# A change to a kernel

A Trainium2 kernel in Tile for eight cores. Each change is traced through the code before it is run; then its result is given, and at the end why.

## The inputs

From the reference program:

~~~python
kernel_name = 'mk_cond_seq_d2_seqx_r4_0ddc69'
~~~

The reference program's inputs, by name, type and shape, before any split over the cores:

~~~text
x: bfloat16 [4, 512, 256]
cond_1024: bfloat16 [4, 256]
L0_cond_ln1_w: bfloat16 [256]
L0_cond_ln1_b: bfloat16 [256]
L0_cond_ln2_w: bfloat16 [256]
L0_cond_ln2_b: bfloat16 [256]
L0_cond_wq: bfloat16 [256, 256]
L0_cond_bq: bfloat16 [256]
L0_cond_wk: bfloat16 [256, 256]
L0_cond_bk: bfloat16 [256]
L0_cond_wv: bfloat16 [256, 256]
L0_cond_bv: bfloat16 [256]
L0_cond_wo: bfloat16 [256, 256]
L0_cond_bo: bfloat16 [256]
L0_cond_wt_attn: bfloat16 [256, 512]
L0_cond_bt_attn: bfloat16 [512]
L0_cond_wt_ffn: bfloat16 [256, 512]
L0_cond_bt_ffn: bfloat16 [512]
L0_cond_w1: bfloat16 [256, 1024]
L0_cond_b1: bfloat16 [1024]
L0_cond_w2: bfloat16 [1024, 256]
L0_cond_b2: bfloat16 [256]
L1_cond_Wm: bfloat16 [256, 1536]
L1_cond_bm: bfloat16 [1536]
L1_cond_Lam_re: bfloat16 [64]
L1_cond_Lam_im: bfloat16 [64]
L1_cond_B_re: bfloat16 [64, 256]
L1_cond_B_im: bfloat16 [64, 256]
L1_cond_C_re: bfloat16 [256, 64]
L1_cond_C_im: bfloat16 [256, 64]
L1_cond_D_diag: bfloat16 [256]
L1_cond_log_step: bfloat16 [64]
L1_cond_Wc: bfloat16 [256, 512]
L1_cond_bc: bfloat16 [512]
L1_cond_W1: bfloat16 [256, 1024]
L1_cond_b1: bfloat16 [1024]
L1_cond_W2: bfloat16 [1024, 256]
L1_cond_b2: bfloat16 [256]
~~~

## The kernel

This version passes the check below.

~~~python
import contextlib
import ml_dtypes
import numpy as np
from concourse import bass, mybir
F32 = mybir.dt.float32
BF = mybir.dt.bfloat16
I32 = mybir.dt.int32
AF = mybir.ActivationFunctionType
ALU = mybir.AluOpType
AX = mybir.AxisListType
ENG = mybir.EngineType
EPS = 1e-5
MAGIC = 12582912.0
TWO_PI = float(2 * np.pi * (1 - 1e-6))
def input_shard_spec():
    return {
        "x": (("core_a", "core_b"), None, None),
        "cond_1024": (("core_a", "core_b"), None),
    }
def _consts():
    c = np.zeros((128, 450), np.float32)
    c[:, 0:128] = np.eye(128)
    for p in range(128):
        c[p, 128 + (p + 64) % 128] = 1.0
    c[0, 256:384] = 1.0
    for h in range(2):
        c[:, 384 + 32 * h:400 + 32 * h] = np.arange(1, 17)
        c[:, 400 + 32 * h:416 + 32 * h] = 16 * np.arange(16) + 256 * h
    c[0:64, 448] = 1.0
    c[64:, 448] = -1.0
    c[:, 449] = 1.0
    return c.astype(ml_dtypes.bfloat16)
def _selector():
    c = np.zeros((8, 2, 4, 128), np.float32)
    for r in range(8):
        c[r, r // 4, r % 4, :] = 1.0
    return c.reshape(8, 1024).astype(ml_dtypes.bfloat16)
def kernel(tc, ins, outs):
    nc = tc.nc
    out = outs[0]
    V, S, G, P = nc.vector, nc.scalar, nc.gpsimd, nc.tensor
    with contextlib.ExitStack() as es:
        sb = es.enter_context(tc.tile_pool(name="sb", bufs=1))
        wk2 = es.enter_context(tc.tile_pool(name="wk2", bufs=2))
        wk4 = es.enter_context(tc.tile_pool(name="wk4", bufs=4))
        PS = bass.MemoryType.PSUM
        pp = es.enter_context(tc.tile_pool(name="pp", bufs=1, space=PS))
        wkp9 = es.enter_context(tc.tile_pool(name="wkp9", bufs=9))
        es.enter_context(tc.manual_schedule())
        def T(name, shape, dtype=F32):
            return sb.tile(shape, dtype, name=name)
        def wview(key):
            return ins[key][:, :].rearrange("(t p) n -> p t n", p=128)
        def rview(key, lo=0, n=None):
            r = ins[key][:] if n is None else ins[key][lo:lo + n]
            return r.rearrange("(o n) -> o n", o=1)
        def chunks(key, lo=0, n=None):
            r = ins[key][:] if n is None else ins[key][lo:lo + n]
            return r.rearrange("(t p) -> t p", p=128)
        cst = T("cst", [128, 450], BF)
        ident = cst[:, 0:128]
        swp = cst[:, 128:256]
        e0 = cst[:, 256:384]
        sg = cst[:, 448:449]
        RC1 = T("RC1", [128, 128], BF)
        RC2 = T("RC2", [128, 128], BF)
        BP = T("BP", [128, 1280], BF)
        SEL = T("SEL", [128, 2, 512], BF)
        BC = T("BC", [128, 2, 128], BF)
        wqp = T("wqp", [128, 2, 16, 32], BF)
        wkp = T("wkp", [128, 2, 16, 32], BF)
        RC0 = T("RC0", [8, 128], BF)
        bS = [pp.tile([128, 512], F32, name=f"bS{i}") for i in range(3)]
        bT = [pp.tile([128, 512], F32, name=f"bT{i}") for i in range(4)]
        bA = pp.tile([128, 512], F32, name="bA")
        QM = T("QM", [128, 4, 2, 256], BF)
        Ms = T("Ms", [128, 8, 128], BF)
        Vau = T("Vau", [128, 4, 16, 17], BF)
        ones1 = T("ones1", [1, 1], BF)
        mhalf = T("mhalf", [128, 2])
        mone = T("mone", [128, 1])
        ebase = T("ebase", [128, 1])
        hsel = T("hsel", [128, 2])
        V.memset(wqp[:], 0.0)
        V.memset(ones1[:], 1.0)
        V.memset(RC1[:], 0.0)
        V.memset(RC1[32:36, :].rearrange("p (j d) -> p j d", d=32)[:, :, 16:17], 1.0)
        V.memset(mhalf[:], -0.5)
        V.memset(RC2[:], 0.0)
        V.memset(wkp[:], 0.0)
        V.memset(ebase[:], float(np.e))
        V.memset(mone[:], -1.0)
        V.memset(hsel[:, 0:1], 0.0)
        V.memset(hsel[:, 1:2], 1.0)
        V.memset(BC[:], 0.0)
        V.memset(BP[:], 0.0)
        x_sb = T("x_sb", [128, 4, 256], BF)
        cond_r = T("cond_r", [1, 256], BF)
        R3 = T("R3", [3, 64], BF)
        wta = T("wta", [128, 2, 512], BF)
        wk_s = T("wk_s", [128, 2, 256], BF)
        wq_s = T("wq_s", [128, 2, 256], BF)
        wv_s = T("wv_s", [128, 2, 256], BF)
        wo_s = T("wo_s", [128, 2, 256], BF)
        wtf = T("wtf", [128, 2, 512], BF)
        Wm_s = T("Wm_s", [128, 2, 1536], BF)
        Wc_s = T("Wc_s", [128, 2, 512], BF)
        w1_s = T("w1_s", [128, 2, 1024], BF)
        w2_s = T("w2_s", [128, 8, 256], BF)
        W1_s = T("W1_s", [128, 2, 1024], BF)
        W2_s = T("W2_s", [128, 8, 256], BF)
        Bst = T("Bst", [128, 256], BF)
        Cst = T("Cst", [128, 2, 3, 64], BF)
        B2_r = T("B2_r", [1, 256], BF)
        cdram = nc.inline_tensor(_consts(), name="cst_tab")
        sdram = nc.inline_tensor(_selector(), name="sel_tab")
        D = nc.sync.dma_start
        Dg = G.dma_start
        def padded(t):
            return t.rearrange("p (j d) -> p j d", d=32)[:, :, 0:16]
        D(out=x_sb[:], in_=ins["x"][0].rearrange("(t p) d -> p t d", p=128))
        S.dma_start(out=cond_r[:], in_=ins["cond_1024"][:, :])
        D(out=cst[:], in_=cdram[:, :])
        D(out=wta[:], in_=wview("L0_cond_wt_attn"))
        Dg(out=RC0[0:4, :], in_=chunks("L0_cond_bt_attn"))
        Dg(out=RC0[4:6, :], in_=chunks("L0_cond_ln1_w"))
        Dg(out=RC0[6:8, :], in_=chunks("L0_cond_ln1_b"))
        for i, key in enumerate(("L1_cond_log_step", "L1_cond_Lam_im", "L1_cond_Lam_re")):
            D(out=R3[i:i + 1, :], in_=rview(key))
        D(out=wk_s[:], in_=wview("L0_cond_wk"))
        D(out=wq_s[:], in_=wview("L0_cond_wq"))
        D(out=padded(RC1[0:4, :]), in_=ins["L0_cond_bq"][:].rearrange("(g j d) -> g j d", g=4, j=4))
        D(out=padded(RC1[32:36, :]), in_=ins["L0_cond_bk"][:].rearrange("(g j d) -> g j d", g=4, j=4))
        D(out=BP[0:1, 0:256], in_=rview("L0_cond_bv"))
        D(out=wv_s[:], in_=wview("L0_cond_wv"))
        D(out=wtf[:], in_=wview("L0_cond_wt_ffn"))
        D(out=Wm_s[:], in_=wview("L1_cond_Wm"))
        D(out=Wc_s[:], in_=wview("L1_cond_Wc"))
        D(out=RC2[18:20, :], in_=chunks("L0_cond_ln2_w"))
        D(out=RC2[20:22, :], in_=chunks("L0_cond_ln2_b"))
        D(out=RC2[22:24, :], in_=chunks("L1_cond_D_diag"))
        D(out=BP[0:1, 768:1024], in_=rview("L1_cond_bm", 1280, 256))
        D(out=W2_s[:], in_=wview("L1_cond_W2"))
        D(out=B2_r[:], in_=rview("L1_cond_b2"))
        D(out=Bst[0:64, :], in_=ins["L1_cond_B_re"][:, :])
        D(out=Bst[64:128, :], in_=ins["L1_cond_B_im"][:, :])
        D(out=Cst[:, :, 0, :], in_=wview("L1_cond_C_re"))
        D(out=Cst[:, :, 1, :], in_=wview("L1_cond_C_im"))
        D(out=wo_s[:], in_=wview("L0_cond_wo"))
        D(out=BP[0:1, 256:512], in_=rview("L0_cond_bo"))
        D(out=w1_s[:], in_=wview("L0_cond_w1"))
        D(out=w2_s[:], in_=wview("L0_cond_w2"))
        D(out=BP[0:1, 512:768], in_=rview("L0_cond_b2"))
        D(out=W1_s[:], in_=wview("L1_cond_W1"))
        D(out=BC[0:8, 1, :], in_=chunks("L1_cond_b1"))
        half_v = V.partition_id() & 1
        G.memset(Ms[:], 0.0)
        half_g = G.partition_id() & 1
        slot = V.partition_id() & 6
        hm = T("hm", [128, 1])
        rv = T("rv", [128, 8, 2])
        evs = [T(f"ev{q}", [128, 8, 256], BF) for q in range(2)]
        yo = [T(f"yo{q}", [128, 256], BF) for q in range(2)]
        cc = es.enter_context(tc.collective(replica_groups=[list(range(8))], shared_outs=[rv[:], evs[0][:], evs[1][:]], sems=3))
        def gts(o, a, s1, op0, s2=None, op1=None, eng=None):
            eng = eng or G
            if op1 is None:
                eng.tensor_scalar(out=o, in0=a, scalar1=s1, scalar2=None, op0=op0)
            else:
                eng.tensor_scalar(out=o, in0=a, scalar1=s1, scalar2=s2, op0=op0, op1=op1)
        def gtt(o, a, b, op, eng=None):
            (eng or G).tensor_tensor(out=o, in0=a, in1=b, op=op)
        mv1 = T("mv1", [128, 4, 2])
        rs1 = T("rs1", [128, 4])
        ve1 = T("ve1", [128, 4])
        xh = T("xh", [128, 4, 256], BF)
        tT = T("tT", [128, 2], BF)
        r0 = T("r0", [128, 8])
        r1 = T("r1", [128, 36])
        wz = wqp[:].rearrange("p a b c -> p (a b c)")
        def warmup(n):
            for _ in range(n):
                P.matmul(bS[2][:], wz[:, 0:128], wz[:, 0:512], start=True, stop=True)
        S.preload_act_table_set("trig_and_small")
        warmup(5)
        half_pe = P.partition_id() & 1
        for c in range(2):
            P.matmul(bA[:, c:c + 1], cond_r[0:1, c * 128:(c + 1) * 128], ones1[:], start=True, stop=True)
        S.copy(tT[:], bA[:, 0:2])
        warmup(2)
        for b in range(2):
            sts = []
            for t in (2 * b, 2 * b + 1):
                st = wk4.tile([128, 6], F32, name="st")
                V.bn_stats(out=st[:], in_=x_sb[:, t, :])
                sts.append(st)
            for t in (2 * b, 2 * b + 1):
                V.bn_aggr(out=mv1[:, t, :], in_=sts[t % 2][:])
            gts(ve1[:, 2 * b:2 * b + 2], mv1[:, 2 * b:2 * b + 2, 1], EPS, ALU.add, eng=V)
            gtt(rs1[:, 2 * b:2 * b + 2], ve1[:, 2 * b:2 * b + 2], mhalf[:, 0:2], ALU.pow)
        c1p = bT[0]
        for i in range(4):
            for k in range(2):
                P.matmul(c1p[:, i:i + 1], wta[:, k, i * 128:(i + 1) * 128], tT[:, k:k + 1], start=(k == 0), stop=(k == 1))
        P.matmul(bT[2][:, 0:8], RC0[:], cst[0:8, 0:8], start=True, stop=True)
        S.copy(r0[:], bT[2][:, 0:8])
        lam = T("lam", [128, 3])
        for o in (0, 64):
            P.matmul(bT[1][o:o + 64, 0:3], R3[:], cst[0:3, 0:3], start=True, stop=True)
        S.copy(lam[:], bT[1][:, 0:3])
        warmup(1)
        tTb = T("tTb", [128, 2, 128], BF)
        md1 = T("md1", [128, 4])
        m1 = T("m1", [128, 4])
        tmp1 = T("tmp1", [128, 2])
        bq4 = T("bq4", [128, 4])
        bkc = r1[:, 32:36]
        dtc = T("dtc", [128, 1])
        th = T("th", [128, 1])
        ph = T("ph", [128, 2, 32])
        phr = T("phr", [128, 2, 32])
        E = T("E", [128, 2, 32])
        cs1 = E[:, :, 0]
        lr, li = lam[:, 2:3], lam[:, 1:2]
        lrc = T("lrc", [128, 1])
        it1 = T("it1", [128, 256])
        gtt(dtc[:], ebase[:], lam[:, 0:1], ALU.pow)
        gts(th[:], li, dtc[:], ALU.mult, float(1.0 / (2 * np.pi)), ALU.mult)
        gts(ph[:, 1, :], cst[:, bass.ds(half_g * 32 + 384, 32)], th[:], ALU.mult)
        gts(ph[:, 0, :], ph[:, 1, :], 0.25, ALU.add)
        gts(phr[:], ph[:], MAGIC, ALU.add, MAGIC, ALU.subtract)
        gtt(ph[:], ph[:], phr[:], ALU.subtract)
        xnT = T("xnT", [128, 2, 512], BF)
        tps_ = [bS[b][:].rearrange("p (d q) -> p d q", d=2) for b in range(2)]
        def xhat(b):
            for t in (2 * b, 2 * b + 1):
                V.tensor_scalar(out=xh[:, t, :], in0=x_sb[:, t, :], scalar1=mv1[:, t, 0:1], scalar2=rs1[:, t:t + 1],
                                op0=ALU.subtract, op1=ALU.mult)
                for d in range(2):
                    P.matmul(tps_[b][:, d, (t % 2) * 128:(t % 2 + 1) * 128], xh[:, t, d * 128:(d + 1) * 128], ident, start=True, stop=True)
        def xn_ev(b):
            cs_ = slice(b * 256, b * 256 + 256)
            S.activation(xnT[:, 0, cs_], tps_[b][:, 0, :], AF.Identity, scale=m1[:, 0:1], bias=m1[:, 2:3])
            V.tensor_scalar(out=xnT[:, 1, cs_], in0=tps_[b][:, 1, :], scalar1=m1[:, 1:2], scalar2=m1[:, 3:4], op0=ALU.mult, op1=ALU.add)
        warmup(1)
        S.copy(wkp[:, :, :, 0:16], wk_s[:].rearrange("p t (h d) -> p t h d", d=16))
        V.tensor_tensor(out=md1[:], in0=c1p[:, 0:4], in1=r0[:, 0:4], op=ALU.add)
        V.scalar_tensor_tensor(out=m1[:, 0:2], in0=md1[:, 2:4], scalar=1.0, in1=r0[:, 4:6], op0=ALU.add, op1=ALU.mult)
        V.scalar_tensor_tensor(out=tmp1[:], in0=md1[:, 2:4], scalar=1.0, in1=r0[:, 6:8], op0=ALU.add, op1=ALU.mult)
        V.tensor_tensor(out=m1[:, 2:4], in0=tmp1[:], in1=md1[:, 0:2], op=ALU.add)
        xhat(0)
        P.matmul(bT[3][:, 0:36], RC1[:], cst[:, 0:36], start=True, stop=True)
        P.matmul(bS[2][:], ident, x_sb[:, 0:2, :].rearrange("p a b -> p (a b)"), start=True, stop=True)
        xhat(1)
        S.copy(wqp[:, :, :, 0:16], wq_s[:].rearrange("p t (h d) -> p t h d", d=16))
        xn_ev(0)
        S.copy(r1[:], bT[3][:, 0:36])
        gts(bq4[:], r1[:, 0:4], 0.25, ALU.mult)
        G.memset(Vau[:, :, :, 16:17], 1.0)
        xn_ev(1)
        for _ in range(2):
            P.matmul(bS[2][:], ident, x_sb[:, 0:2, :].rearrange("p a b -> p (a b)"), start=True, stop=True)
        G.memset(QM[:], 0.0)
        G.memset(SEL[:], 0.0)
        Dg(out=RC2[0:4, :], in_=chunks("L0_cond_bt_ffn"))
        Dg(out=RC2[4:14, :], in_=chunks("L1_cond_bm", 0, 1280))
        Dg(out=RC2[14:18, :], in_=chunks("L1_cond_bc"))
        D(out=SEL[0:8, :, :].rearrange("p a b -> p (a b)"), in_=sdram[:, :])
        D(out=BC[0:8, 0, :], in_=chunks("L0_cond_b1"))
        QT = T("QT", [128, 4, 256], BF)
        KA = T("KA", [128, 4, 512], BF)
        QA = T("QA", [128, 8, 128], BF)
        def kproj(g, bank):
            for k in range(2):
                P.matmul(bank[:], wkp[:, k, 4 * g:4 * g + 4, :].rearrange("p h d -> p (h d)"), xnT[:, k, :], start=(k == 0), stop=(k == 1))
        def qproj(g, bank):
            for k in range(2):
                P.matmul(bank[:, 0:256], wqp[:, k, 4 * g:4 * g + 4, :].rearrange("p h d -> p (h d)"),
                         xnT[:, k, bass.ds(half_pe * 256, 256)], start=(k == 0), stop=(k == 1))
        def k_ev(g, bank):
            S.activation(KA[:, g, :], bank[:], AF.Identity, bias=bkc[:, g:g + 1])
        def q_ev(g, bank):
            V.tensor_scalar(out=QT[:, g, :], in0=bank[:, 0:256], scalar1=0.25, scalar2=bq4[:, g:g + 1], op0=ALU.mult, op1=ALU.add)
        def q_mask(g):
            for i in range(2):
                p = slice(32 * (i + 1), 32 * (i + 2))
                G.tensor_copy(out=QM[p, g, i, :], in_=QT[p, g, :])
        def vproj(tt, bank):
            vp = bank[:].rearrange("p (i n) -> p i n", i=2)
            for i in range(2):
                t = 2 * tt + i
                P.matmul(vp[:, i, :], e0, BP[:, 0:256], start=True, stop=False)
                for k in range(2):
                    P.matmul(vp[:, i, :], xnT[:, k, t * 128:(t + 1) * 128], wv_s[:, k, :], start=False, stop=(k == 1))
        def v_ev(tt, bank):
            S.copy(Vau[:, 2 * tt:2 * tt + 2, :, 0:16], bank[:].rearrange("p (t h d) -> p t h d", t=2, d=16))
        def smm(u, j, full=False):
            if u > 7:
                return
            qt, g = u // 4, u % 4
            sbk = bS[(4 * u + j) % 3]
            if full:
                P.matmul(sbk[:], QM[:, g, j - 1, qt * 128:(qt + 1) * 128], KA[:, g, :], start=True, stop=True)
            else:
                p = slice(32 * j, 32 * j + 32)
                P.matmul(sbk[:], QT[p, g, qt * 128:(qt + 1) * 128], KA[p, g, :], start=True, stop=True)
        def smax(u, j):
            if u > 7:
                return
            V.tensor_reduce(out=Ms[:, u, 32 * j + 16:32 * j + 17], in_=bS[(4 * u + j) % 3][:], axis=AX.X, op=ALU.max, negate=True)
        def aug(u):
            qt, g = u // 4, u % 4
            qa = bT[1][:, 0:128]
            P.matmul(qa, ident, QT[:, g, qt * 128:(qt + 1) * 128], start=True, stop=False)
            P.matmul(qa, Ms[:, u, :], ident, start=False, stop=True)
            S.copy(QA[:, u, :], qa)
        def sc_mm(u, js):
            g = u % 4
            for k in range(4):
                for j in js:
                    p = slice(32 * j, 32 * j + 32)
                    P.matmul(bT[j][:, k * 128:(k + 1) * 128], KA[p, g, k * 128:(k + 1) * 128], QA[p, u, :], start=True, stop=True)
        def sc_exp(u, js):
            for j in js:
                PT = wkp9.tile([128, 4, 128], BF, name="PT")
                S.activation(PT[:], bT[j][:].rearrange("p (k q) -> p k q", k=4), AF.Exp)
                pts[(u, j)] = PT
        pts = {}
        A = bA[:, 0:272].rearrange("p (h d) -> p h d", d=17)
        def av(u, js):
            g = u % 4
            for j in js:
                h = 4 * g + j
                PT = pts.pop((u, j))
                for k in range(4):
                    P.matmul(A[:, h, :], PT[:, k, :], Vau[:, k, h, :], start=(k == 0), stop=(k == 3))
        def fill(n):
            for _ in range(n):
                P.matmul(bA[:, 320:512], ident, KA[:, 0, 0:192], start=True, stop=True)
        md = T("md", [128, 18])
        q1 = T("q1", [128, 18])
        m2 = T("m2", [128, 4])
        m4 = T("m4", [128, 4])
        diagG = T("diagG", [128, 2, 128], BF)
        diagD = T("diagD", [128, 2, 128], BF)
        CS = T("CS", [128, 2, 256])
        Crp = T("Crp", [128, 2, 256], BF)
        rc = T("rc", [128, 1])
        BT = T("BT", [128, 2, 256], BF)
        Wc1 = T("Wc1", [128, 256], BF)
        Wc2 = T("Wc2", [128, 256], BF)
        W2g = T("W2g", [128, 8, 256], BF)
        zl = T("zl", [128, 256])
        Pl = T("Pl", [128, 2, 256], BF)
        uT = T("uT", [128, 2, 256], BF)
        Y = [bS[2][:, 0:256], bS[1][:, 0:256]]
        def ln_a(Yt):
            st = wk4.tile([128, 6], F32, name="st")
            V.bn_stats(out=st[:], in_=Yt)
            mv = wk4.tile([128, 2], F32, name="mv")
            V.bn_aggr(out=mv[:], in_=st[:])
            ve = wk4.tile([128, 1], F32, name="ve")
            gts(ve[:], mv[:, 1:2], EPS, ALU.add, eng=V)
            rs = wk4.tile([128, 1], F32, name="rs")
            gtt(rs[:], ve[:], mhalf[:, 0:1], ALU.pow)
            return mv, rs
        def ln_b(Yt, mr):
            xa = wk2.tile([128, 256], BF, name="xa")
            V.tensor_scalar(out=xa[:], in0=Yt, scalar1=mr[0][:, 0:1], scalar2=mr[1][:], op0=ALU.subtract, op1=ALU.mult)
            return xa
        def tr_mm(xa, bank):
            tp = bank[:, 0:256].rearrange("p (d q) -> p d q", d=2)
            for d in range(2):
                P.matmul(tp[:, d, :], xa[:, d * 128:(d + 1) * 128], ident, start=True, stop=True)
            return tp
        def tr_ev(tp, dst, scale, bias, act):
            for d in range(2):
                if act and d == 1:
                    S.activation(dst[:, d, :], tp[:, d, :], AF.Identity, scale=scale[:, d:d + 1], bias=bias[:, d:d + 1])
                else:
                    V.tensor_scalar(out=dst[:, d, :], in0=tp[:, d, :], scalar1=scale[:, d:d + 1], scalar2=bias[:, d:d + 1],
                                    op0=ALU.mult, op1=ALU.add)
        def ffn_pre(lay, q, bank, warm=0):
            for i in range(warm):
                P.matmul(bank[:], ident, KA[:, 0, :], start=True, stop=True)
            P.matmul(bank[:], BC[:, lay, :], SEL[:, q, :], start=True, stop=True)
            return bank[:].rearrange("p (a b) -> p a b", a=4)
        def ffn_up(F, hn, w1, q):
            for i in range(4):
                f = 4 * q + i
                for k in range(2):
                    P.matmul(F[:, i, :], w1[:, k, f * 128:(f + 1) * 128], hn[:, k, :], start=False, stop=(k == 1), skip_group_check=True)
        def gelu(hT, F, q, func):
            S.activation(hT[:, q], F, func)
        def ffn_dn(hT, q, w2, bcol, Yt):
            if q == 0:
                P.matmul(Yt, e0, BP[:, bcol:bcol + 256], start=False, stop=False, skip_group_check=True)
            for i in range(4):
                f = 4 * q + i
                P.matmul(Yt, hT[:, q, i, :], w2[:, f, :], start=False, stop=(f == 7), skip_group_check=True)
        def y_init(qt):
            P.matmul(Y[qt], ident, x_sb[:, bass.ds(half_pe * 2 + qt, 1), :].rearrange("p a b -> p (a b)"), start=True, stop=False)
            P.matmul(Y[qt], e0, BP[:, 256:512], start=False, stop=False)
        def ot_ev(tp, qt):
            oT = wk2.tile([128, 2, 128], BF, name="oT")
            V.tensor_copy(out=oT[:], in_=tp)
            for k in range(2):
                P.matmul(Y[qt], oT[:, k, :], wo_s[:, k, :], start=False, stop=(k == 1))
        def s5_up(qt, bank):
            qs = slice(qt * 128, (qt + 1) * 128)
            up = bank[:, 0:256].rearrange("p (d q) -> p d q", d=2)
            for i in range(2):
                for k in range(2):
                    P.matmul(up[:, i, :], BT[:, k, i * 128:(i + 1) * 128], uT[:, k, qs], start=(k == 0), stop=(k == 1))
            return up
        def s5_rot(up, qt):
            qs = slice(qt * 128, (qt + 1) * 128)
            t12 = wk2.tile([128, 2, 128], F32, name="t12")
            V.tensor_tensor(out=t12[:], in0=up, in1=CS[:, :, qs], op=ALU.mult)
            return t12
        def s5_scan(t12, qt):
            qs = slice(qt * 128, (qt + 1) * 128)
            w = wk2.tile([128, 128], F32, name="w")
            V.tensor_tensor(out=w[:], in0=t12[:, 0, :], in1=t12[:, 1, :], op=ALU.add)
            V.tensor_tensor_scan(out=zl[:, qs], data0=rc[:].broadcast_to([128, 128]), data1=w[:],
                                 initial=(0.0 if qt == 0 else zl[:, 127:128]), op0=ALU.mult, op1=ALU.add)
        def s5_out(qt):
            qs = slice(qt * 128, (qt + 1) * 128)
            V.tensor_tensor(out=Pl[:, :, qs], in0=CS[:, :, qs],
                            in1=zl[:, qs].rearrange("p (o l) -> p o l", o=1).broadcast_to([128, 2, 128]), op=ALU.mult)
            Yt = Y[qt]
            for d in range(2):
                P.matmul(Yt[:, d * 128:(d + 1) * 128], uT[:, d, qs], diagD[:, d, :], start=False, stop=False, skip_group_check=True)
            P.matmul(Yt, Pl[:, 0, qs], Wc1[:], start=False, stop=False, skip_group_check=True)
            P.matmul(Yt, Pl[:, 1, qs], Wc2[:], start=False, stop=False, skip_group_check=True)
        def pre_exp():
            S.activation(rc[:], lrc[:], AF.Exp)
            rpow = T("rpow", [128, 256])
            S.activation(rpow[:], it1[:], AF.Exp, scale=lrc[:])
            return rpow
        cr = T("cr", [128, 42])
        c2r, r2 = cr[:, 0:18], cr[:, 18:42]
        def pre_cv(part):
            for n in range(part * 6, part * 6 + 6):
                W, c0 = (wtf, n * 128) if n < 4 else (Wm_s, (n - 4) * 128) if n < 14 else (Wc_s, (n - 14) * 128)
                for k in range(2):
                    P.matmul(bA[:, 272 + n:273 + n], W[:, k, c0:c0 + 128], tT[:, k:k + 1], start=(k == 0), stop=(k == 1))
        def pre_r2():
            P.matmul(bA[:, 290:314], RC2[:], cst[:, 0:24], start=True, stop=True)
            S.copy(cr[:], bA[:, 272:314])
        def pre_cols():
            gtt(md[:], c2r, r2[:, 0:18], ALU.add)
            gts(q1[:], md[:], 1.0, ALU.add)
            gtt(m2[:, 0:2], q1[:, 2:4], r2[:, 18:20], ALU.mult)
            m2t = T("m2t", [128, 2])
            gtt(m2t[:], q1[:, 2:4], r2[:, 20:22], ALU.mult)
            gtt(m2[:, 2:4], m2t[:], md[:, 0:2], ALU.add)
            gtt(m4[:, 0:2], q1[:, 14:16], q1[:, 12:14], ALU.mult)
            m4t = T("m4t", [128, 2])
            gtt(m4t[:], q1[:, 12:14], md[:, 16:18], ALU.mult)
            gtt(m4[:, 2:4], m4t[:], md[:, 10:12], ALU.add)
            gD = T("gD", [128, 2])
            gtt(gD[:], md[:, 8:10], r2[:, 22:24], ALU.mult)
            gD_ref.append(gD)
        gD_ref = []
        def pre_diag():
            for d in range(2):
                gts(diagG[:, d, :], ident, md[:, 8 + d:9 + d], ALU.mult)
                gts(diagD[:, d, :], ident, gD_ref[0][:, d:d + 1], ALU.mult)
        def pre_tables(rpow):
            Ea = E[:, :, 16:32].rearrange("p c (a o) -> p c a o", o=1)
            Eb = E[:, :, 0:16].rearrange("p c (o b) -> p c o b", o=1)
            def ab(ca, cb):
                return Ea[:, ca].broadcast_to([128, 16, 16]), Eb[:, cb].broadcast_to([128, 16, 16])
            tq = T("tq", [128, 4, 256])
            for i, (ca, cb) in enumerate(((0, 0), (1, 1), (1, 0), (0, 1))):
                a, b = ab(ca, cb)
                gtt(tq[:, i, :].rearrange("p (a b) -> p a b", a=16), a, b, ALU.mult)
            gtt(CS[:, 0, :], tq[:, 0, :], tq[:, 1, :], ALU.subtract)
            gtt(CS[:, 1, :], tq[:, 2, :], tq[:, 3, :], ALU.add)
            rph = T("rph", [128, 256])
            gts(rph[:], rpow[:], hm[:], ALU.mult)
            for i in range(2):
                gtt(Crp[:, i, :], CS[:, i, :], rph[:], ALU.mult)
        def pre_B():
            nr = T("nr", [128, 2])
            gts(nr[:, 0:1], cs1[:, 0:1], rc[:], ALU.mult, -1.0, ALU.add)
            gts(nr[:, 1:2], cs1[:, 1:2], rc[:], ALU.mult)
            den = T("den", [128, 4])
            gtt(den[:, 0:1], lr, lr, ALU.mult)
            gtt(den[:, 1:2], li, li, ALU.mult)
            gtt(den[:, 2:3], den[:, 0:1], den[:, 1:2], ALU.add)
            rden = T("rden", [128, 1])
            gtt(rden[:], den[:, 2:3], mone[:], ALU.pow)
            gg = T("gg", [128, 6])
            gtt(gg[:, 0:1], nr[:, 0:1], lr, ALU.mult)
            gtt(gg[:, 1:2], nr[:, 1:2], li, ALU.mult)
            gtt(gg[:, 0:1], gg[:, 0:1], gg[:, 1:2], ALU.add)
            gtt(gg[:, 2:3], nr[:, 1:2], lr, ALU.mult)
            gtt(gg[:, 3:4], nr[:, 0:1], li, ALU.mult)
            gtt(gg[:, 2:3], gg[:, 2:3], gg[:, 3:4], ALU.subtract)
            gre = T("gre", [128, 1])
            gim = T("gim", [128, 1])
            gtt(gre[:], gg[:, 0:1], rden[:], ALU.mult)
            gtt(gim[:], gg[:, 2:3], rden[:], ALU.mult)
            sgim = T("sgim", [128, 1])
            gtt(sgim[:], gim[:], sg, ALU.mult)
            ngre = T("ngre", [128, 1])
            gts(ngre[:], gre[:], sg, ALU.mult, -1.0, ALU.mult)
            Gb = T("Gb", [128, 256], BF)
            gt1 = T("gt1", [128, 4, 128])
            gts(gt1[:, 0, :], swp, sgim[:], ALU.mult)
            gts(gt1[:, 1, :], swp, ngre[:], ALU.mult)
            gts(gt1[:, 2, :], ident, gre[:], ALU.mult)
            gts(gt1[:, 3, :], ident, gim[:], ALU.mult)
            gtt(Gb[:].rearrange("p (a b) -> p a b", a=2), gt1[:, 0:2, :], gt1[:, 2:4, :], ALU.add)
            Gb_ref.append(Gb)
        Gb_ref = []
        def pre_B2():
            bp = bS[1][:].rearrange("p (d n) -> p d n", d=2)
            for d in range(2):
                P.matmul(bp[:, d, :], Bst[:, d * 128:(d + 1) * 128], Gb_ref[0][:], start=True, stop=True)
            V.tensor_copy(out=BT[:], in_=bp)
        def pre_C():
            sg2 = T("sg2", [128, 1])
            G.tensor_copy(out=Cst[:, :, 2, :], in_=Cst[:, :, 0, :])
            gts(sg2[:], sg, 2.0, ALU.mult)
            return sg2
        def pre_C2(sg2):
            wp = bS[1][:].rearrange("p (d n) -> p d n", d=2)
            for i in range(2):
                for d in range(2):
                    P.matmul(wp[:, i, d * 128:(d + 1) * 128], Cst[:, d, i:i + 2, :].rearrange("p a b -> p (a b)"), diagG[:, d, :], start=True, stop=True)
            V.tensor_scalar(out=Wc1[:], in0=wp[:, 0, :], scalar1=sg2[:], scalar2=None, op0=ALU.mult)
            V.tensor_scalar(out=Wc2[:], in0=wp[:, 1, :], scalar1=-2.0, scalar2=None, op0=ALU.mult)
        def pre_gf():
            gfp = bS[1]
            P.matmul(gfp[:, 0:256], e0, BP[:, 768:1024], start=True, stop=False)
            for k in range(2):
                P.matmul(gfp[:, 0:256], tTb[:, k, :], Wm_s[:, k, 1280:1536], start=False, stop=(k == 1))
            gf = T("gf", [128, 256], BF)
            V.tensor_copy(out=gf[:], in_=gfp[:, 0:256])
            return gf
        def pre_W2(gf):
            for f in range(8):
                gtt(W2g[:, f, :], W2_s[:, f, :], gf[:], ALU.mult)
            gtt(BP[0:1, 1024:1280], B2_r[:], gf[0:1, :], ALU.mult)
        kproj(0, bT[0])
        k_ev(0, bT[0])
        qproj(0, bT[1])
        q_ev(0, bT[1])
        kproj(1, bT[2])
        qproj(1, bT[3])
        for j in range(3):
            smm(0, j)
        q_ev(1, bT[3])
        k_ev(1, bT[2])
        S.activation(E[:], ph[:], AF.Sin, scale=TWO_PI)
        S.preload_act_table_set("exp_and_others")
        smax(0, 0)
        vproj(0, bT[0])
        smm(0, 3)
        kproj(2, bA)
        qproj(2, bT[3])
        smax(0, 1)
        smm(1, 0)
        k_ev(2, bA)
        vproj(1, bT[2])
        smax(0, 2)
        smm(1, 1)
        v_ev(0, bT[0])
        smax(0, 3)
        gtt(lrc[:], lr, dtc[:], ALU.mult)
        G.tensor_copy(out=tTb[:], in_=tT[:].rearrange("p (k o) -> p k o", o=1).broadcast_to([128, 2, 128]))
        for g in range(2):
            q_mask(g)
        G.iota(it1[:], pattern=[[1, 256]], base=1, channel_multiplier=0, allow_small_or_imprecise_dtypes=True)
        Asb = T("Asb", [128, 16, 17])
        rec0 = T("rec0", [128, 16])
        on0 = T("on0", [128, 16, 16], BF)
        for u in range(8):
            fu = u >= 1
            aug(u)
            if u > 0:
                sc_exp(u - 1, (3,))
            smm(u + 1, 2, fu)
            if u == 5:
                S.copy(Asb[:], A)
            elif u > 1:
                av(u - 1, (0, 1, 2))
            if u == 0:
                v_ev(1, bT[2])
            if u == 1:
                qproj(3, bA)
            smax(u + 1, 0)
            if u == 0:
                q_ev(2, bT[3])
                q_mask(2)
                kproj(3, bA)
            if u == 1:
                q_ev(3, bA)
                q_mask(3)
                V.tensor_copy(out=hm[:], in_=hsel[:, bass.ds(half_v, 1)])
            smm(u + 1, 3)
            sc_mm(u, (0, 1))
            smax(u + 1, 1)
            smm(u + 2, 0)
            sc_exp(u, (0, 1))
            sc_mm(u, (2, 3))
            if u == 5:
                V.reciprocal(out=rec0[:], in_=Asb[:, :, 16])
                gtt(on0[:], Asb[:, :, 0:16], rec0[:].rearrange("p (h o) -> p h o", o=1).broadcast_to([128, 16, 16]), ALU.mult)
                av(4, (0, 1, 2))
            if u == 1:
                av(0, (0, 1, 2))
            smax(u + 1, 2)
            smm(u + 2, 1, fu)
            if u == 0:
                k_ev(3, bA)
            else:
                av(u - 1, (3,))
            smax(u + 1, 3)
            sc_exp(u, (2,))
            if u in (1, 2, 3):
                pre_cv(u - 1)
            if 1 <= u < 7:
                fill(2)
            if u == 2:
                rpow = pre_exp()
                pre_tables(rpow)
                pre_B()
            if u == 3:
                pre_r2()
                pre_cols()
                pre_diag()
                sg2 = pre_C()
            if u == 6:
                y_init(0)
                ot0 = tr_mm(on0[:].rearrange("p h d -> p (h d)"), bS[0])
        sc_exp(7, (3,))
        gf = pre_gf()
        ot_ev(ot0, 0)
        mr = ln_a(Y[0])
        pre_W2(gf)
        pre_B2()
        x0 = ln_b(Y[0], mr)
        S.preload_act_table_set("gelu_and_others")
        hn0 = wk2.tile([128, 2, 128], BF, name="hn")
        tp = tr_mm(x0, bS[0])
        tr_ev(tp, hn0, m2[:, 0:2], m2[:, 2:4], False)
        av(7, (0, 1, 2, 3))
        rec1 = T("rec1", [128, 16])
        on1 = T("on1", [128, 16, 16], BF)
        V.reciprocal(out=rec1[:], in_=A[:, :, 16])
        V.tensor_tensor(out=on1[:], in0=A[:, :, 0:16], in1=rec1[:].rearrange("p (h o) -> p h o", o=1).broadcast_to([128, 16, 16]), op=ALU.mult)
        F0 = [ffn_pre(0, 0, bT[0]), None]
        ffn_up(F0[0], hn0, w1_s, 0)
        hT0 = wk2.tile([128, 2, 4, 128], BF, name="hT")
        gelu(hT0, F0[0], 0, AF.Gelu)
        pre_C2(sg2)
        y_init(1)
        ot1 = tr_mm(on1[:].rearrange("p h d -> p (h d)"), bA)
        F0[1] = ffn_pre(0, 1, bT[1])
        ffn_up(F0[1], hn0, w1_s, 1)
        gelu(hT0, F0[1], 1, AF.Gelu)
        ot_ev(ot1, 1)
        mr1 = ln_a(Y[1])
        ffn_dn(hT0, 0, w2_s, 512, Y[0])
        ffn_dn(hT0, 1, w2_s, 512, Y[0])
        x1 = ln_b(Y[1], mr1)
        F1 = [ffn_pre(0, q, bT[2 + q], 2 * q) for q in range(2)]
        hn1 = wk2.tile([128, 2, 128], BF, name="hn")
        tp = tr_mm(x1, bA)
        tr_ev(tp, hn1, m2[:, 0:2], m2[:, 2:4], True)
        mr0 = ln_a(Y[0])
        hT1 = wk2.tile([128, 2, 4, 128], BF, name="hT")
        for q in range(2):
            ffn_up(F1[q], hn1, w1_s, q)
            gelu(hT1, F1[q], q, AF.Gelu)
        xb0 = ln_b(Y[0], mr0)
        tp = tr_mm(xb0, bS[0])
        tr_ev(tp, uT[:, :, 0:128], q1[:, 6:8], md[:, 4:6], False)
        up0 = s5_up(0, bT[0])
        ffn_dn(hT1, 0, w2_s, 512, Y[1])
        ffn_dn(hT1, 1, w2_s, 512, Y[1])
        t12 = s5_rot(up0, 0)
        mr1 = ln_a(Y[1])
        s5_scan(t12, 0)
        xb1 = ln_b(Y[1], mr1)
        tp = tr_mm(xb1, bA)
        tr_ev(tp, uT[:, :, 128:256], q1[:, 6:8], md[:, 4:6], True)
        S.preload_act_table_set("gelu_apprx_tanh_and_others")
        up1 = s5_up(1, bT[1])
        t12 = s5_rot(up1, 1)
        s5_scan(t12, 1)
        zin = T("zin", [128, 1])
        Pc = T("Pc", [128, 2, 256], BF)
        cc.remote_dma_broadcast_einops(rv[:], zl[:, 254:256], remote_sem=cc.sems[0], repeat="R p f -> S p R f")
        for qt in range(2):
            s5_out(qt)
        cc.wait_inc(cc.sems[0], 16, acquire=[rv[:]])
        V.tensor_copy(out=zin[:], in_=rv[:, bass.ds(slot, 1), 1:2].rearrange("p a b -> p (a b)"))
        for qt in range(2):
            qs = slice(qt * 128, (qt + 1) * 128)
            V.tensor_scalar(out=Pc[:, :, qs], in0=Crp[:, :, qs], scalar1=zin[:], scalar2=None, op0=ALU.mult)
        mrs = []
        for qt in range(2):
            qs = slice(qt * 128, (qt + 1) * 128)
            P.matmul(Y[qt], Pc[:, 0, qs], Wc1[:], start=False, stop=False, skip_group_check=True)
            P.matmul(Y[qt], Pc[:, 1, qs], Wc2[:], start=False, stop=True, skip_group_check=True)
            mrs.append(ln_a(Y[qt]))
        F = [[None, None], [None, None]]
        hT = [wk2.tile([128, 2, 4, 128], BF, name="hT") for _ in range(2)]
        F[0] = [ffn_pre(1, q, bT[q], 2) for q in range(2)]
        hns, xcs = [], []
        for qt in range(2):
            xcs.append(ln_b(Y[qt], mrs[qt]))
            hns.append(wk2.tile([128, 2, 128], BF, name="hn"))
        tp = tr_mm(xcs[0], bS[0])
        tr_ev(tp, hns[0], m4[:, 0:2], m4[:, 2:4], True)
        ffn_up(F[0][0], hns[0], W1_s, 0)
        tp = tr_mm(xcs[1], bA)
        tr_ev(tp, hns[1], m4[:, 0:2], m4[:, 2:4], True)
        gelu(hT[0], F[0][0], 0, AF.Gelu_apprx_tanh)
        ffn_up(F[0][1], hns[0], W1_s, 1)
        gelu(hT[0], F[0][1], 1, AF.Gelu_apprx_tanh)
        F[1][0] = ffn_pre(1, 0, bT[2])
        ffn_up(F[1][0], hns[1], W1_s, 0)
        gelu(hT[1], F[1][0], 0, AF.Gelu_apprx_tanh)
        F[1][1] = ffn_pre(1, 1, bT[3])
        ffn_dn(hT[0], 0, W2g, 1024, Y[0])
        ffn_dn(hT[0], 1, W2g, 1024, Y[0])
        ffn_up(F[1][1], hns[1], W1_s, 1)
        gelu(hT[1], F[1][1], 1, AF.Gelu_apprx_tanh)
        ffn_dn(hT[1], 0, W2g, 1024, Y[1])
        ffn_dn(hT[1], 1, W2g, 1024, Y[1])
        of = out[:, :, :].rearrange("b l d -> (b l) d").rearrange("(r t p) d -> p t r d", r=8, t=2)
        for qt in range(2):
            V.tensor_copy(out=yo[qt][:], in_=Y[qt])
            cc.remote_dma_broadcast_einops(evs[qt][:], yo[qt][:], remote_sem=cc.sems[1 + qt], repeat="R p f -> S p R f")
        for qt in range(2):
            cc.wait_inc(cc.sems[1 + qt], 16, acquire=[evs[qt][:]])
            nc.sync.dma_start(out=of[:, qt, :, :], in_=evs[qt][:])
~~~

## The check

Each version is built for the chip and then run in the instruction-level simulator with its race detector on. The run must end, and the outputs must be finite and agree with the reference within bounds. A version can fail by a data race, a semaphore race, a deadlock, NaN or inf, wrong values, a read of memory that it has not written, or a refusal by the build. The simulator fills memory that was never written with NaN and refuses most reads of bytes that still belong to an earlier tile. Tile gives a tile its slot at its first write; tiles of one tag take their slots in the order in which the code first writes them, while other ready work may be reordered; a deadlock over slots is found when the kernel is built.

## Change 1, to the kernel above

~~~diff
--- before.py
+++ after.py
@@ -601,6 +601,8 @@
                 q_ev(3, bA)
                 q_mask(3)
                 V.tensor_copy(out=hm[:], in_=hsel[:, bass.ds(half_v, 1)])
+            if 2 <= u < 7 or u == 0:
+                fill(2)
             smm(u + 1, 3)
             sc_mm(u, (0, 1))
             smax(u + 1, 1)
@@ -623,8 +625,8 @@
             sc_exp(u, (2,))
             if u in (1, 2, 3):
                 pre_cv(u - 1)
-            if 1 <= u < 7:
-                fill(2)
+            if u < 7:
+                fill(3 if u > 3 else 2)
             if u == 2:
                 rpow = pre_exp()
                 pre_tables(rpow)
~~~

### Trace

1. The diff, hunk by hunk.
   - Hunk 1 adds `fill(2)` when `2 <= u < 7 or u == 0`. It sits after the `if u == 0` and `if u == 1` blocks and before `smm(u + 1, 3)`. It touches bank bA, columns 320:512, and reads `ident` and `KA[:, 0, 0:192]`.
   - Hunk 2 changes the late fill from `1 <= u < 7` with 2 matmuls to `u < 7` with 3 for u = 4, 5, 6 and 2 otherwise. u = 0 is new. Same bank and operands.

2. Operand legality. `fill` runs `P.matmul(bA[:, 320:512], ident, KA[:, 0, 0:192], start=True, stop=True)`. The output is 192 fp32 columns, 768 bytes, inside one 2 KiB bank. Both operands are bf16 in SBUF. KA group 0 is written by `k_ev(0, bT[0])` before the loop, so nothing unwritten is read.

3. Hunk 1, middle trips u = 2, 3, 4, 6. Does the start flag damage an open accumulation? The Trainium skill's PSUM page says a first matmul clears the written bits of the whole 2 KiB bank in the quadrants it writes. The groups of more than one matmul in bA are `av`, with k = 0..3 closed by `stop=(k == 3)`, and `pre_cv`, with k = 0..1 closed likewise. No fill lies inside either loop. Data is kept when only bits are cleared, and columns 0:272 and 272:314 lie below 320, so A and the cv columns survive.

4. Trip u = 5. `S.copy(Asb[:], A)` reads bA and the new PE writes follow. Tile serialises a same-bank pair of two engines, so the fill waits for the copy. `av(4, (0, 1, 2))` comes afterwards and starts its own groups.

5. Trip u = 1. The new early fill is skipped. `qproj(3, bA)` writes columns 0:256 and `q_ev(3, bA)` reads those; the late fill comes after them.

6. Trip u = 0 in hunk 1. What lives in bA then? The order on this trip is `aug(0)`, `smm(1, 2)`, `v_ev(1, bT[2])`, `smax(1, 0)`, `q_ev(2, bT[3])`, `q_mask(2)`, `kproj(3, bA)`, then the new `fill(2)`. `kproj` writes `bank[:]`, all 512 columns, closed at k = 1. Its only reader, `k_ev(3, bA)`, stands much later in the trip, in `if u == 0: k_ev(3, bA)` after `smm(u + 2, 1, fu)`.

7. Does any line evacuate bA between the two? The lines between are `smm(1, 3)`, `sc_mm(0, (0, 1))`, `smax`, `smm(2, 0)`, `sc_exp`, `sc_mm(0, (2, 3))`, `smax`, `smm(2, 1)`; they use bS and bT only. Nothing saves columns 320:512.

8. Consequence. PE writes land in issue order, so fill replaces columns 320:512 of the group 3 projection with `ident.T @ KA[:, 0, 0:192]`, which is group 0's keys 0..191. Tile's dependencies order `k_ev` after both, which is race-free but delivers the overwritten data. `KA[:, 3, 320:512]` is then group 0's keys plus bias `bkc[:, 3]`.

9. Size of the error. Row 32j+16 of KA group 0 already holds 1.0, from the ones put in `RC1[32:36, ...][:, :, 16:17]`. The bias adds 1.0 again, so that row is 2 for 192 of the 512 keys. In `sc_mm` these keys get q·k' minus twice the maximum. Heads 12..15 of units u = 3 and u = 7 therefore weight 192 keys wrongly for every query of every core. The values stay finite: the maxima come from the same KA, and the denominator still holds the 320 good keys.

10. Late fill at u = 0 (hunk 2). It follows `k_ev(3, bA)`, so it waits for that read, and `qproj(3, bA)` at u = 1 comes later with its own start. The third matmul at u = 4..6 behaves like the first two: columns 320:512 have no later reader before a fresh write by `tr_mm` into 0:256.

11. Weighing. No race, slot cycle or illegal operand shows in the changed lines. The fault is the fill at u = 0 between `kproj(3, bA)` and `k_ev(3, bA)`; it is met on every schedule that keeps program order on PE. The forecast is finite but wrong attention in four heads, carried through `wo_s` and the residual to the output. The one doubt is whether the bounds, which are not printed, are loose enough to hide it.

Verdict before the run: it gives wrong values (chance of passing: 9 in 100).

### Result

The version produced NaN or inf.

~~~text
concourse.bass_interp.WorkerFailure: Worker process crashed during simulation: 1 (exit code 1), 2 (exit code 1), 3 (exit code 1), 4 (exit code 1), 5 (exit code 1), 6 (exit code 1), 7 (exit code 1), 8 (exit code 1)
Worker 1 raised bass_rust.NonfiniteError: rec0_396 has 32 nonfinite elements, 0.09765625%
(The other workers' errors are in this exception's `raised`, and on stderr.)
~~~

## Trying a fix

Step 8 found it: the u = 0 `fill(2)` overwrites `kproj(3, bA)` before `k_ev(3, bA)`. The 32 nonfinite `rec0` elements likely mean zero denominators, correcting step 9: a large maximum from a bad key can underflow all 320 good keys. The two fills must precede `kproj(3, bA)`.

~~~diff
--- before.py
+++ after.py
@@ -597,4 +597,5 @@
                 q_ev(2, bT[3])
                 q_mask(2)
+                fill(2)
                 kproj(3, bA)
             if u == 1:
@@ -602,5 +603,5 @@
                 q_mask(3)
                 V.tensor_copy(out=hm[:], in_=hsel[:, bass.ds(half_v, 1)])
-            if 2 <= u < 7 or u == 0:
+            if 2 <= u < 7:
                 fill(2)
             smm(u + 1, 3)
~~~

Before `kproj(3, bA)` the last content of bA is the group 2 projection, which `k_ev(2, bA)` reads before the loop. The fill waits for that read, as `kproj` already had to, and `kproj` then rewrites all 512 columns with its own start. Counts of fill matmuls stay as the change set them. The other fills sit between closed groups and touch only columns 320:512. A hidden second fault is the small remaining risk. Chance of passing: 93 in 100.

The patched version passed the check.

The run passed, which bears out the overwrite at u = 0; the route to zero denominators was not observed. The patched version was not run on a chip. The patch cures the fault and keeps every fill matmul, moving only the early u = 0 pair, from just after `kproj(3, bA)` to just before it. "The two fills must precede `kproj(3, bA)`" is too strong: a place after `k_ev(3, bA)` would also be safe.

## Why change 1 failed

The deciding rule comes from the code and the Trainium skill's PSUM page: matmul writes land in issue order, and a started matmul overwrites. Before the change nothing wrote bA between `kproj(3, bA)` and `k_ev(3, bA)`; the first `fill` came at u = 1.

Step 9's finite forecast fails on the arithmetic. The overwritten keys' rows 32j+16 hold 2, and `aug` puts the negated maximum m in that row of the query, so those 192 keys get s - 2m and the others s - m. Where m is large and belongs to an overwritten key, that key's exponent is -m, and the others can lie far below zero too. If every exponential underflows, `Asb[:, :, 16]` is 0 and its reciprocal is infinite. This is the likely route, since input magnitudes are not printed.

On a chip the same ordered overwrite would corrupt group 3's keys, so this is harm, though no chip run is shown.

The trace in hindsight. Steps 6 to 8 found the overwrite, but step 9 went wrong: "The values stay finite: the maxima come from the same KA, and the denominator still holds the 320 good keys." It assumed that some good key has an exponent near zero. `smax` takes the maximum over all 512 columns of the bank, so that maximum may belong to one of the 192 overwritten keys, and nothing printed bounds how far the other 320 lie below it.

The row value 2, which step 9 itself worked out, breaks the guarantee that the largest exponential is near 1, and `V.reciprocal(out=rec0[:], in_=Asb[:, :, 16])` has no guard. That made NaN or inf a live outcome before the run, though the score sizes needed to choose between it and finite wrong values are not printed. Step 11 repeats the error when it forecasts "finite but wrong attention in four heads".

Step 10 is loosely argued: `tr_mm` into columns 0:256 is no fresh write of 320:512. The late fills are harmless because those columns have no later reader of the fill. The patched version keeps these late fills and passes.

To carry over. When a filler matmul is added to a shared PSUM bank, check each trip for a result in the columns it writes that still awaits its read, and, where the filler has the start flag, for an accumulation group still open in that bank. If the overwrite breaks a softmax's max subtraction, check whether the denominator can reach zero before calling the result finite.
